# Final normalisation and output store of the last stage, with the last block's closing product split by columns, and an earlier load for the third adapter's preparation

A Trainium2 kernel in Tile, reviewed for correctness before it was run.

## The reference

~~~python
import numpy as np
import jax
import jax.numpy as jnp
def _softmax(x, axis=-1):
    return jax.nn.softmax(x, axis=axis)
def _gelu(x):
    return jax.nn.gelu(x, approximate=True)
def _silu(x):
    return jax.nn.silu(x)
def _sigmoid(x):
    return jax.nn.sigmoid(x)
def _layernorm(x, axis=-1, eps=1e-05):
    m = jnp.mean(x, axis=axis, keepdims=True)
    v = jnp.var(x, axis=axis, keepdims=True)
    return (x - m) / jnp.sqrt(v + eps)
def _scatter_add(tgt, idx, src, axis=0):
    return tgt.at[idx].add(src)
def _segment_sum(src, seg, n):
    return jax.ops.segment_sum(src, seg, n)
kernel_name = 'mk_seq_postln_d2_jaxref_r4_9bc4da'
def setup_inputs(seed: int=0):
    np.random.seed(seed)
    _w = jnp.asarray
    def _L0_attn_setup():
        import jax, jax.numpy as jnp
        import numpy as np
        BLOCK_H = 32
        BLOCK_W = 32
        N_FEAT = 1024
        K_FEAT = 1024
        key = jax.random.key(seed)
        k1, k2, k3 = jax.random.split(key, 3)
        data = jax.random.normal(k1, (4, 256, K_FEAT), dtype=jnp.float32)
        weight = jax.random.normal(k2, (N_FEAT, K_FEAT), dtype=jnp.float32) * 0.02
        nb, kb = (N_FEAT // BLOCK_H, K_FEAT // BLOCK_W)
        block_pattern = jax.random.randint(k3, (nb, kb), 0, 2, dtype=jnp.int32)
        mask = jnp.repeat(jnp.repeat(block_pattern, BLOCK_H, axis=0), BLOCK_W, axis=1)
        return {'data': data, 'weight': weight, 'mask': mask}
    _L0_attn_in = _L0_attn_setup()
    def _L0_ffn_setup():
        import jax, jax.numpy as jnp
        import numpy as np
        LORA_RANK = 16
        LORA_ALPHA = 16
        LORA_SCALE = LORA_ALPHA / LORA_RANK
        key = jax.random.key(seed)
        k1, k2, k3, k4, k5 = jax.random.split(key, 5)
        B, S, D_IN, D_OUT, N_LORA, R = (8, 512, 1024, 1024, 3, LORA_RANK)
        std = 1.0 / np.sqrt(D_IN)
        x = jax.random.normal(k1, (B, S, D_IN), dtype=jnp.float32)
        weight = jax.random.truncated_normal(k2, -3.0, 3.0, (D_OUT, D_IN), dtype=jnp.float32) * std
        bias = jax.random.normal(k3, (D_OUT,), dtype=jnp.float32) * 0.01
        lora_A = jax.random.normal(k4, (N_LORA, R, D_IN), dtype=jnp.float32) * std
        lora_B = jax.random.normal(k5, (N_LORA, D_OUT, R), dtype=jnp.float32) * 0.02
        lora_start_indices = jnp.arange(4, dtype=jnp.int64) * 2
        return {'x': x, 'weight': weight, 'bias': bias, 'lora_A': lora_A, 'lora_B': lora_B, 'lora_start_indices': lora_start_indices}
    _L0_ffn_in = _L0_ffn_setup()
    def _L1_attn_setup():
        import jax, jax.numpy as jnp
        import numpy as np
        DEPTH, DIM, DFF, VOCAB = (4, 128, 512, 1024)
        EPS = 1e-05
        def layernorm(x, w, b):
            mu = jnp.mean(x, axis=-1, keepdims=True)
            var = jnp.mean((x - mu) ** 2, axis=-1, keepdims=True)
            return (x - mu) * jax.lax.rsqrt(var + EPS) * w + b
        def sconv(x, phazor_c, last_conv_c):
            B, L, D = x.shape
            r = jnp.abs(phazor_c)
            p = jnp.tanh(r) * jnp.exp(1j * jnp.angle(phazor_c))
            prog = p[None, :] ** jnp.arange(L, dtype=jnp.float32)[:, None]
            filt_fft = jnp.fft.fft(prog, n=2 * L, axis=0)
            x_fft = jnp.fft.fft(x.astype(jnp.complex64), n=2 * L, axis=1)
            conv = jnp.fft.ifft(filt_fft[None] * x_fft, axis=1)[:, :L]
            conv = conv + last_conv_c[None, None, :] * prog[None] * p[None, None, :]
            return conv.real.astype(x.dtype)
        def _forward(x, Win, bin, ln1_w, ln1_b, phz_re, phz_im, lc_re, lc_im, sc_lin, ln2_w, ln2_b, W1, b1, W2, b2, lnl_w, lnl_b, Wout, bout):
            h = jnp.einsum('blv,dv->bld', x, Win) + bin
            def body(h, p):
                l1w, l1b, pr, pi, lr, li, scl, l2w, l2b, w1, b1_, w2, b2_ = p
                y = jax.nn.silu(layernorm(h, l1w, l1b))
                y = sconv(y, pr + 1j * pi, lr + 1j * li)
                h = h + y * scl
                y = layernorm(h, l2w, l2b)
                y = jax.nn.silu(jnp.einsum('bld,fd->blf', y, w1) + b1_)
                y = jnp.einsum('blf,df->bld', y, w2) + b2_
                return (h + y, None)
            xs = (ln1_w, ln1_b, phz_re, phz_im, lc_re, lc_im, sc_lin, ln2_w, ln2_b, W1, b1, W2, b2)
            h, _ = jax.lax.scan(body, h, xs)
            h = layernorm(h, lnl_w, lnl_b)
            return jnp.einsum('bld,vd->blv', h, Wout) + bout
        key = jax.random.key(seed)
        ks = jax.random.split(key, 20)
        f32 = jnp.float32
        inp = {}
        inp['x'] = jax.random.normal(ks[0], (2, 1024, VOCAB), dtype=f32)
        inp['Win'] = jax.random.normal(ks[1], (DIM, VOCAB), dtype=f32) * VOCAB ** (-0.5)
        inp['bin'] = jnp.zeros((DIM,), f32)
        inp['ln1_w'] = jnp.ones((DEPTH, DIM), f32)
        inp['ln1_b'] = jnp.zeros((DEPTH, DIM), f32)
        ang = 2 * np.pi * jnp.arange(DIM, dtype=f32) / DIM
        mag = jnp.abs(jax.random.normal(ks[2], (DEPTH, DIM), dtype=f32))
        inp['phz_re'] = mag * jnp.cos(ang)[None]
        inp['phz_im'] = mag * jnp.sin(ang)[None]
        inp['lc_re'] = jax.random.normal(ks[3], (DEPTH, DIM), dtype=f32)
        inp['lc_im'] = jax.random.normal(ks[4], (DEPTH, DIM), dtype=f32)
        inp['sc_lin'] = jnp.ones((DEPTH, DIM), f32)
        inp['ln2_w'] = jnp.ones((DEPTH, DIM), f32)
        inp['ln2_b'] = jnp.zeros((DEPTH, DIM), f32)
        inp['W1'] = jax.random.normal(ks[5], (DEPTH, DFF, DIM), dtype=f32) * DIM ** (-0.5)
        inp['b1'] = jnp.zeros((DEPTH, DFF), f32)
        inp['W2'] = jax.random.normal(ks[6], (DEPTH, DIM, DFF), dtype=f32) * DFF ** (-0.5)
        inp['b2'] = jnp.zeros((DEPTH, DIM), f32)
        inp['lnl_w'] = jnp.ones((DIM,), f32)
        inp['lnl_b'] = jnp.zeros((DIM,), f32)
        inp['Wout'] = jax.random.normal(ks[7], (VOCAB, DIM), dtype=f32) * DIM ** (-0.5)
        inp['bout'] = jnp.zeros((VOCAB,), f32)
        return inp
    _L1_attn_in = _L1_attn_setup()
    def _L1_ffn_setup():
        import jax, jax.numpy as jnp
        import numpy as np
        IMAGE_START_POS = 34
        Q_START = IMAGE_START_POS + 144 + 1
        Q_END = -1
        LORA_ALPHA = 32
        LORA_RANK = 16
        SCALING = LORA_ALPHA / LORA_RANK
        key = jax.random.key(seed)
        ks = jax.random.split(key, 7)
        B_, S, D, O, E, R = (4, 512, 1024, 1024, 8, LORA_RANK)
        s = 0.02
        return {'x': jax.random.normal(ks[0], (B_, S, D), jnp.float32), 'W': jax.random.normal(ks[1], (O, D), jnp.float32) * s, 'b': jax.random.normal(ks[2], (O,), jnp.float32) * s, 'A': jax.random.normal(ks[3], (E, R, D), jnp.float32) * s, 'B': jax.random.normal(ks[4], (E, O, R), jnp.float32) * s, 'router_W': jax.random.normal(ks[5], (E, D), jnp.float32) * s, 'router_b': jax.random.normal(ks[6], (E,), jnp.float32) * s}
    _L1_ffn_in = _L1_ffn_setup()
    _d = {'L0_attn_data': _L0_attn_in['data'], 'L0_attn_weight': _L0_attn_in['weight'], 'L0_attn_mask': _L0_attn_in['mask'], 'L0_ffn_weight': _L0_ffn_in['weight'], 'L0_ffn_bias': _L0_ffn_in['bias'], 'L0_ffn_lora_A': _L0_ffn_in['lora_A'], 'L0_ffn_lora_B': _L0_ffn_in['lora_B'], 'L0_ffn_lora_start_indices': _L0_ffn_in['lora_start_indices'], 'L1_attn_Win': _L1_attn_in['Win'], 'L1_attn_bin': _L1_attn_in['bin'], 'L1_attn_ln1_w': _L1_attn_in['ln1_w'], 'L1_attn_ln1_b': _L1_attn_in['ln1_b'], 'L1_attn_phz_re': _L1_attn_in['phz_re'], 'L1_attn_phz_im': _L1_attn_in['phz_im'], 'L1_attn_lc_re': _L1_attn_in['lc_re'], 'L1_attn_lc_im': _L1_attn_in['lc_im'], 'L1_attn_sc_lin': _L1_attn_in['sc_lin'], 'L1_attn_ln2_w': _L1_attn_in['ln2_w'], 'L1_attn_ln2_b': _L1_attn_in['ln2_b'], 'L1_attn_W1': _L1_attn_in['W1'], 'L1_attn_b1': _L1_attn_in['b1'], 'L1_attn_W2': _L1_attn_in['W2'], 'L1_attn_b2': _L1_attn_in['b2'], 'L1_attn_lnl_w': _L1_attn_in['lnl_w'], 'L1_attn_lnl_b': _L1_attn_in['lnl_b'], 'L1_attn_Wout': _L1_attn_in['Wout'], 'L1_attn_bout': _L1_attn_in['bout'], 'L1_ffn_W': _L1_ffn_in['W'], 'L1_ffn_b': _L1_ffn_in['b'], 'L1_ffn_A': _L1_ffn_in['A'], 'L1_ffn_B': _L1_ffn_in['B'], 'L1_ffn_router_W': _L1_ffn_in['router_W'], 'L1_ffn_router_b': _L1_ffn_in['router_b']}
    _x0 = _d['L0_attn_data']
    _d['L0_attn_data'] = jax.random.normal(jax.random.fold_in(jax.random.key(seed), 1), (4, 1024, 1024), dtype=_x0.dtype)
    del _x0
    return _d
def reference(L0_attn_data, L0_attn_weight, L0_attn_mask, L0_ffn_weight, L0_ffn_bias, L0_ffn_lora_A, L0_ffn_lora_B, L0_ffn_lora_start_indices, L1_attn_Win, L1_attn_bin, L1_attn_ln1_w, L1_attn_ln1_b, L1_attn_phz_re, L1_attn_phz_im, L1_attn_lc_re, L1_attn_lc_im, L1_attn_sc_lin, L1_attn_ln2_w, L1_attn_ln2_b, L1_attn_W1, L1_attn_b1, L1_attn_W2, L1_attn_b2, L1_attn_lnl_w, L1_attn_lnl_b, L1_attn_Wout, L1_attn_bout, L1_ffn_W, L1_ffn_b, L1_ffn_A, L1_ffn_B, L1_ffn_router_W, L1_ffn_router_b):
    def _L0_attn_ref(data, weight, mask):
        import jax, jax.numpy as jnp
        import numpy as np
        BLOCK_H = 32
        BLOCK_W = 32
        N_FEAT = 1024
        K_FEAT = 1024
        N, K = weight.shape
        nb, kb = (N // BLOCK_H, K // BLOCK_W)
        block_mask = mask.reshape(nb, BLOCK_H, kb, BLOCK_W).astype(jnp.float32).sum(axis=(1, 3)) > 0
        elem_mask = jnp.repeat(jnp.repeat(block_mask, BLOCK_H, axis=0), BLOCK_W, axis=1)
        w_masked = weight * elem_mask.astype(weight.dtype)
        out = jnp.einsum('bsk,nk->bsn', data, w_masked)
        return out
    def _L0_ffn_ref(x, weight, bias, lora_A, lora_B, lora_start_indices):
        import jax, jax.numpy as jnp
        import numpy as np
        LORA_RANK = 16
        LORA_ALPHA = 16
        LORA_SCALE = LORA_ALPHA / LORA_RANK
        y = jnp.einsum('bsd,od->bso', x, weight) + bias
        B = x.shape[0]
        seg = jnp.searchsorted(lora_start_indices, jnp.arange(B), side='right') - 1
        adapter_idx = jnp.clip(seg - 1, 0, lora_A.shape[0] - 1)
        A = lora_A[adapter_idx]
        Bw = lora_B[adapter_idx]
        lo = jnp.einsum('bsr,bor->bso', jnp.einsum('bsd,brd->bsr', x, A), Bw) * LORA_SCALE
        use_lora = (seg > 0)[:, None, None]
        return y + jnp.where(use_lora, lo, jnp.zeros((), dtype=y.dtype))
    def _L1_attn_ref(x, Win, bin, ln1_w, ln1_b, phz_re, phz_im, lc_re, lc_im, sc_lin, ln2_w, ln2_b, W1, b1, W2, b2, lnl_w, lnl_b, Wout, bout):
        import jax, jax.numpy as jnp
        import numpy as np
        DEPTH, DIM, DFF, VOCAB = (4, 128, 512, 1024)
        EPS = 1e-05
        def layernorm(x, w, b):
            mu = jnp.mean(x, axis=-1, keepdims=True)
            var = jnp.mean((x - mu) ** 2, axis=-1, keepdims=True)
            return (x - mu) * jax.lax.rsqrt(var + EPS) * w + b
        def sconv(x, phazor_c, last_conv_c):
            B, L, D = x.shape
            r = jnp.abs(phazor_c)
            p = jnp.tanh(r) * jnp.exp(1j * jnp.angle(phazor_c))
            prog = p[None, :] ** jnp.arange(L, dtype=jnp.float32)[:, None]
            filt_fft = jnp.fft.fft(prog, n=2 * L, axis=0)
            x_fft = jnp.fft.fft(x.astype(jnp.complex64), n=2 * L, axis=1)
            conv = jnp.fft.ifft(filt_fft[None] * x_fft, axis=1)[:, :L]
            conv = conv + last_conv_c[None, None, :] * prog[None] * p[None, None, :]
            return conv.real.astype(x.dtype)
        def _forward(x, Win, bin, ln1_w, ln1_b, phz_re, phz_im, lc_re, lc_im, sc_lin, ln2_w, ln2_b, W1, b1, W2, b2, lnl_w, lnl_b, Wout, bout):
            h = jnp.einsum('blv,dv->bld', x, Win) + bin
            def body(h, p):
                l1w, l1b, pr, pi, lr, li, scl, l2w, l2b, w1, b1_, w2, b2_ = p
                y = jax.nn.silu(layernorm(h, l1w, l1b))
                y = sconv(y, pr + 1j * pi, lr + 1j * li)
                h = h + y * scl
                y = layernorm(h, l2w, l2b)
                y = jax.nn.silu(jnp.einsum('bld,fd->blf', y, w1) + b1_)
                y = jnp.einsum('blf,df->bld', y, w2) + b2_
                return (h + y, None)
            xs = (ln1_w, ln1_b, phz_re, phz_im, lc_re, lc_im, sc_lin, ln2_w, ln2_b, W1, b1, W2, b2)
            h, _ = jax.lax.scan(body, h, xs)
            h = layernorm(h, lnl_w, lnl_b)
            return jnp.einsum('bld,vd->blv', h, Wout) + bout
        return _forward(x, Win, bin, ln1_w, ln1_b, phz_re, phz_im, lc_re, lc_im, sc_lin, ln2_w, ln2_b, W1, b1, W2, b2, lnl_w, lnl_b, Wout, bout)
    def _L1_ffn_ref(x, W, b, A, B, router_W, router_b):
        import jax, jax.numpy as jnp
        import numpy as np
        IMAGE_START_POS = 34
        Q_START = IMAGE_START_POS + 144 + 1
        Q_END = -1
        LORA_ALPHA = 32
        LORA_RANK = 16
        SCALING = LORA_ALPHA / LORA_RANK
        x_q = x[:, Q_START:Q_END, :]
        q = x_q.mean(axis=1)
        logits = q @ router_W.T + router_b
        routing = jax.nn.softmax(logits, axis=-1)
        base = x @ W.T + b
        t = jnp.einsum('bsd,erd->bser', x, A)
        lora = jnp.einsum('bser,eor,be->bso', t, B, routing) * SCALING
        return base + lora
    x = L0_attn_data
    x = _layernorm(x + _L0_attn_ref(x, L0_attn_weight, L0_attn_mask), axis=-1)
    x = _layernorm(x + _L0_ffn_ref(x, L0_ffn_weight, L0_ffn_bias, L0_ffn_lora_A, L0_ffn_lora_B, L0_ffn_lora_start_indices), axis=-1)
    x = _layernorm(x + _L1_attn_ref(x, L1_attn_Win, L1_attn_bin, L1_attn_ln1_w, L1_attn_ln1_b, L1_attn_phz_re, L1_attn_phz_im, L1_attn_lc_re, L1_attn_lc_im, L1_attn_sc_lin, L1_attn_ln2_w, L1_attn_ln2_b, L1_attn_W1, L1_attn_b1, L1_attn_W2, L1_attn_b2, L1_attn_lnl_w, L1_attn_lnl_b, L1_attn_Wout, L1_attn_bout), axis=-1)
    x = _layernorm(x + _L1_ffn_ref(x, L1_ffn_W, L1_ffn_b, L1_ffn_A, L1_ffn_B, L1_ffn_router_W, L1_ffn_router_b), axis=-1)
    return x
_drawn_inputs = setup_inputs
def setup_inputs(seed=0):
    import zlib
    import numpy as np
    out = dict(_drawn_inputs(seed))
    spreads = {'L1_attn_bin': (0.0, 0.1),
     'L1_attn_ln1_w': (1.0, 0.2),
     'L1_attn_ln1_b': (0.0, 0.1),
     'L1_attn_sc_lin': (1.0, 0.2),
     'L1_attn_ln2_w': (1.0, 0.2),
     'L1_attn_ln2_b': (0.0, 0.458),
     'L1_attn_b1': (0.0, 0.268),
     'L1_attn_b2': (0.0, 0.1),
     'L1_attn_lnl_w': (1.0, 0.2),
     'L1_attn_lnl_b': (0.0, 0.1),
     'L1_attn_bout': (0.0, 0.1)}
    factors = {'L0_ffn_bias': 4.804,
     'L1_attn_lc_im': 2.891,
     'L1_ffn_b': 3.719,
     'L1_ffn_router_W': 4.211,
     'L1_ffn_router_b': 64.0}
    for name, (base, spread) in spreads.items():
        noise = np.random.default_rng([zlib.crc32(name.encode()), seed]).standard_normal(out[name].shape)
        drawn = base * np.exp(spread * noise) if base else spread * noise
        out[name] = jnp.asarray(drawn.astype(out[name].dtype))
    for name, factor in factors.items():
        out[name] = (out[name] * factor).astype(out[name].dtype)
    return out
~~~

## The kernel before

This version passed the check below.

Parts that the change does not touch are left out, as marked.

~~~python
from contextlib import ExitStack
from functools import partial
import concourse.bass as bass
import concourse.tile as tile
from concourse import mybir
from concourse._compat import with_exitstack
from concourse.bass import ds
from concourse.masks import make_identity
F32 = mybir.dt.float32
I32 = mybir.dt.int32
AF = mybir.ActivationFunctionType
ALU = mybir.AluOpType
AX = mybir.AxisListType
PSUM = bass.MemoryType.PSUM
P = 128
NB = 4
S = 1024
D = 1024
NT = NB * S // P
TB = S // P
KC = D // P
HF = 512
BLK = 32
# ... lines 24 to 27 left out
Q_START, Q_STOP = 179, S - 1
DEPTH, DIM, DFF = 4, 128, 512
FC = DFF // P
EPS = 1e-5
U = 512
NU = NB * S // U
PRODUCT = 3.7
HU = U // 2
LAYER = 13
SHORT = 12
AHEAD = 7
_NAMES = ["ln1_w", "ln1_b", "phz_re", "phz_im", "lc_re", "lc_im", "sc_lin", "ln2_w", "ln2_b", "b2"]
COL = {n: i * DEPTH for i, n in enumerate(_NAMES)}
# ... lines 41 to 44 left out
NCOL = COL["bin"] + 3
# ... lines 46 to 71 left out
):
    nc = tc.nc
    A, G = nc.scalar, nc.gpsimd
    class InOrder:
        def __init__(self, engine):
            self.engine, self.last = engine, None
        def follow(self, ins):
            if self.last is not None:
                tc.add_manual_dep(
# ... lines 81 to 94 left out
    V, T = InOrder(nc.vector), InOrder(nc.tensor)
    NR0 = N_LORA * R0
    NR1 = N_EXP * R1
    const = ctx.enter_context(tc.tile_pool(name="const", bufs=1))
    small = ctx.enter_context(tc.tile_pool(name="small", bufs=2))
    sb = ctx.enter_context(tc.tile_pool(name="sb", bufs=1))
# ... lines 101 to 116 left out
    blocks = const.tile([P, P], F32, name="blocks")
# ... lines 118 to 120 left out
    ones = const.tile([P, P], F32, name="ones")
    G.memset(ones, 1.0)
    avg_d = const.tile([P, 32], F32, name="avg_d")
    G.memset(avg_d, 1.0 / D)
    avg_c = const.tile([P, 32], F32, name="avg_c")
    G.memset(avg_c, 1.0 / DIM)
    eps = const.tile([P, 1], F32, name="eps")
    G.memset(eps, EPS)
    ident = const.tile([P, P], F32, name="ident")
    make_identity(nc, ident)
    cen = const.tile([P, P], F32, name="cen")
    par = const.tile([P, NCOL], F32, name="par")
    def col(name, i=0):
        return par[:, COL[name] + i : COL[name] + i + 1]
    def cols(name, n=DEPTH):
        return par[:, COL[name] : COL[name] + n]
    rad = const.tile([P, DEPTH], F32, name="rad")
    g1i = const.tile([P, DEPTH], F32, name="g1i")
    g2i = const.tile([P, DEPTH], F32, name="g2i")
    b1c = const.tile([P, DEPTH * FC], F32, name="b1c")
    b2c = const.tile([P, DEPTH], F32, name="b2c")
    binc = const.tile([P, 1], F32, name="binc")
    bias1c = const.tile([P, KC], F32, name="bias1c")
    boutc = const.tile([P, KC], F32, name="boutc")
    csc = const.tile([P, DEPTH, P], F32, name="csc")
    sel = const.tile([P, NB], F32, name="sel")
    pick = const.tile([P, NB], I32, name="pick")
    own = const.tile([P, N_EXP], F32, name="own")
    rw = const.tile([P, KC, N_EXP], F32, name="rw")
    rb = const.tile([P, N_EXP], F32, name="rb")
    def big(name, shape, tag, bufs):
        return sb.tile(shape, F32, name=name, tag=tag, bufs=bufs)
# ... lines 153 to 160 left out
    def block(name, shape):
        return big(name, shape, "blk", 5)
    def c4(name):
        return big(name, [P, D], "c4", 2)
    def rank(name):
        return big(name, [P, D], "rank", 2)
    stp = ctx.enter_context(tc.tile_pool(name="ps_st", bufs=1, space=PSUM))
    mmp = ctx.enter_context(tc.tile_pool(name="ps_mm", bufs=4, space=PSUM))
    pcp = ctx.enter_context(tc.tile_pool(name="ps_pc", bufs=2, space=PSUM))
    stats = stp.tile([P, 2, HU], F32, name="stats")
    def stat(tag, n):
        return stats[:, ("sd", "sc").index(tag), :n]
    accp = ctx.enter_context(tc.tile_pool(name="ps_acc", bufs=1, space=PSUM))
    def bank():
        return mmp.tile([P, U], F32, name="mm", tag="mm")
    def spot(name):
        return pcp.tile([P, U], F32, name=name, tag="pc")
    def centre_total(w):
        rs = small.tile([P, 1], F32, name="crow", tag="crow", bufs=4)
# ... lines 180 to 186 left out
    def rstd_rows(sums, n, avg, tag):
# ... lines 188 to 194 left out
        sd = small.tile([P, S // 4], F32, name="sd", tag=tag, bufs=1)
# ... lines 196 to 228 left out
    def right_sums(lo, hi, out):
        for k in range(1, 5):
            right_sum(k, lo, hi, out)
    def halves(w):
        if isinstance(w, list):
            return w
# ... lines 235 to 242 left out
    def centre_cols(dst, src, tot):
        m = small.tile([P, 1], F32, name="mcol")
# ... lines 245 to 247 left out
    def x_tiles():
        return [k8("xT", [P, U // P, 4, P]) for _ in range(2)]
    def product(ps, lhs, rhs, n):
        for c in range(n):
            T.matmul(ps, lhsT=lhs(c), rhs=rhs(c), start=(c == 0), stop=(c == n - 1))
# ... lines 253 to 262 left out
    def put_in(lo, hi, pieces, pe, dve):
# ... lines 264 to 274 left out
        return at
    def later(n, piece):
        put(clock[0] + n, piece)
    taken = set()
# ... lines 279 to 290 left out
    def tick():
        for piece in plan.pop(clock[0], ()):
            piece()
        clock[0] += 1
    def square_in(z, bias, ssum, start):
        s3 = ssum.rearrange("p (t n) -> p t n", n=HU)
        kw = {} if bias is None else dict(bias=bias)
# ... lines 298 to 308 left out
    def z_tiles():
        return [k8("z1", [P, 2, 4, HU]) for _ in range(2)]
    def t_tiles(shape):
        return [k8("tt", [P, 2] + shape) for _ in range(2)]
    def moving(z, t):
        return (z[0][0], t[0][1], t[0][0], t[1][0], z[1][1], z[1][0], t[1][1])
    def t_out(t, cs=None):
        o = [t[0][:, 0], t[0][:, 1], t[1][:, 0], t[1][:, 1]]
        return o if cs is None else [a[:, cs, :] for a in o]
    def streamed(q):
        def weight(p, i):
            w = block("wq", [P, 4, HU])
            nc.sync.dma_start(w, q[SLOTS0[i], p])
            return lambda c, o: w[:, c, ds(o * P, P)]
        return weight
    def on_chip(parts):
        def weight(p, i):
            return lambda c, o: parts[SLOTS0[i]][c][:, ds(p * HU + o * P, P)]
        return weight
    IN_ORDER = [(p, i) for p in range(2) for i in range(7)]
    def project(weight, ops, z, after, early=None, order=IN_ORDER):
        for p, i in order:
            cs = ds(2 * p, 2)
            c11, c12 = z[0][:, 0, cs, :], z[0][:, 1, cs, :]
            c21, c22 = z[1][:, 0, cs, :], z[1][:, 1, cs, :]
            w = weight(p, i)
            ps = bank().rearrange("p (o n) -> p o n", n=HU)
            for o in range(2):
                product(ps[:, o, :], lambda c: w(c, o), ops[i], 4)
            if i == 0:
                A.copy(c11, ps)
            elif i == 1:
                V.tensor_tensor(c21, ps, c11, ALU.add)
            elif i == 2:
                V.tensor_tensor(c12, ps, c21, ALU.add)
            elif i == 3:
                V.tensor_tensor(c22, ps, c12, ALU.add)
                V.tensor_tensor(c21, ps, c21, ALU.add)
            elif i == 4:
                V.tensor_tensor(c12, ps, c12, ALU.add)
            elif i == 5:
                V.tensor_tensor(c11, ps, c11, ALU.add)
            else:
                V.tensor_tensor(c21, ps, c21, ALU.add)
            if early:
                early(p, i)
# ... lines 355 to 358 left out
    def load_x(g):
# ... lines 360 to 376 left out
        return [
            (lambda a: lambda c: a[:, :, c, :])(a) for a in moving(quarter, [[k[:, 0], k[:, 1]] for k in t])
        ]
    def mixed(z, t):
        q = [[z[j][:, h] for h in range(2)] for j in range(2)]
        return [
            (lambda a: lambda c: a[:, c, :])(a) for a in moving(q, [[k[:, 0], k[:, 1]] for k in t])
        ]
    def stage0(ops):
        ssum, z, t = big("ssum", [P, U], "ssum", 2), z_tiles(), t_tiles([4, HU])
        norm = {}
        def after(p, j):
            for c in range(2 * p, 2 * p + 2):
                square_in(z[j][:, :, c, :], None, ssum, p == 0 and j == 0 and c == 0)
        def early(p, i):
            cs = ds(2 * p, 2)
            lo, hi = ([z[j][:, h, cs, :] for h in range(2)] for j in range(2))
            for k in {4: (3,), 5: (1, 2), 6: (4,)}.get(i, ()):
                right_sum(k, lo, hi, t_out(t, cs))
        project(streamed(a0q_s), ops, z, after, early)
        later_rows(1, lambda: norm.update(rs=norm_rows(ssum)))
        return mixed(z, t), norm
    def finish_ln(at, name, z, ssum, bias, then):
        st = {}
        def rows():
            st["rs"] = norm_rows(ssum)
        def part(j):
            for c in range(2 * j, 2 * j + 2):
                rs = st["rs"]
                r = rs if len(z[c].shape) == 2 else rs.rearrange("p (t n) -> p t n", n=HU)
                V.scalar_tensor_tensor(z[c], z[c], bias[:, c : c + 1], r, ALU.add, ALU.mult)
            then(j)
        later_rows(at, rows)
        for j in range(4):
            todo[name, j] = partial(part, j)
    def stage1(g, ops, norm, weight, *order):
        ssum = big("ssum", [P, U], "ssum", 2)
        z = [whole("z2", [P, 2, 4, HU]) for _ in range(2)]
        def after(p, j):
            r4 = norm["rs"].rearrange("p (t o n) -> p t o n", o=1, n=HU)
            r4 = r4.to_broadcast([P, 2, 2, HU])
            y = z[j][:, :, ds(2 * p, 2), :]
            V.tensor_tensor(y, y, r4, ALU.mult)
            for c in range(2 * p, 2 * p + 2):
                k = 4 * j + c
                square_in(z[j][:, :, c, :], bias1c[:, k : k + 1], ssum, k == 0)
        project(weight, ops, z, after, None, *order)
        chunks = [z[c // 4][:, :, c % 4, :] for c in range(KC)]
        def finished(j):
            if j % 2:
                nc.sync.dma_start(x2_s[g][j // 2], z[j // 2])
        def into():
            if g % 2 == 0:
                hs[g // 2] = big("h", [P, S], "h", 2)
            win = c4("win")
            nc.sync.dma_start(win, win_s.rearrange("p c n -> p (c n)"))
            ps = bank()
            product(
                ps.rearrange("p (t n) -> p t n", n=HU),
                lambda c: win[:, ds(c * DIM, DIM)], lambda c: chunks[c], KC,
            )
            A.activation(hs[g // 2][:, ds((g % 2) * U, U)], ps, AF.Identity, bias=binc)
        finish_ln(1 if g else 3, ("stage 1", g), chunks, ssum, bias1c, finished)
        later(8 if g < NU - 1 else 7, into)
    def leave(g):
        st, z = {}, {}
        def load(o):
            if o == 0:
                st["w"] = c4("wout")
                nc.sync.dma_start(st["w"], wout_s)
            if g % 2 == 0:
# ... lines 448 to 452 left out
            nc.sync.dma_start(
                y.rearrange("p (t n) -> p t n", n=HU), x2_s[g][o // 4][:, :, o % 4, :]
            )
            z[o] = y
        def piece(o):
            if o == 0:
                st["sum"] = big("ssum", [P, U], "ssum", 2)
            y = z[o]
            ps = product(
                bank(), lambda _: st["w"][:, ds(o * P, P)],
                lambda _: hs[g // 2][:, ds((g % 2) * U, U)], 1,
            )
            V.tensor_tensor(y, ps, y, ALU.add)
            square_in(
                y.rearrange("p (t n) -> p t n", n=HU), boutc[:, o : o + 1], st["sum"], o == 0
            )
            if o == KC - 1:
                finish_ln(2, ("leave", g), z, st["sum"], boutc, done)
        def done(j):
            if g % 2 == 0 and j == 0:
                qs[g // 2] = small.tile([P, 2, KC], F32, name="qs", tag="qs")
            lo, hi = ((Q_START, U), (0, Q_STOP - U))[g % 2]
            for c in range(2 * j, 2 * j + 2):
                for i in range(2):
                    nc.sync.dma_start(
                        x3_s[g][:, i, c // 4, :, c % 4, :],
                        z[c][:, ds(i * HU, HU)].rearrange("p (m n) -> p m n", n=P),
                    )
                junk = big("sq", [P, U], "sq", 2)
                A.activation(
                    junk[:, lo:hi], z[c][:, lo:hi], AF.Identity,
                    accum_out=qs[g // 2][:, g % 2, c : c + 1],
                )
        return [partial(load, o) for o in range(KC)], [partial(piece, o) for o in range(KC)]
    def route(qs):
        q = small.tile([P, KC, 1], F32, name="q", tag="q")
# ... lines 489 to 491 left out
        qr = small.tile([P, KC, N_EXP], F32, name="qr", tag="qr")
        V.tensor_tensor(qr, rw, q.to_broadcast([P, KC, N_EXP]), ALU.mult)
        qe = small.tile([P, N_EXP], F32, name="qe", tag="qe")
        V.tensor_reduce(qe, qr.rearrange("p c e -> p e c"), AX.X, ALU.add)
        return qe
    def exps(qe):
        lg = stat("sd", N_EXP)
        T.matmul(lg, lhsT=ones, rhs=qe, start=True, stop=True)
        e = small.tile([P, N_EXP], F32, name="e", tag="e")
        V.tensor_tensor(e, lg, rb, ALU.add)
        mx = small.tile([P, 1], F32, name="mx", tag="mx")
        V.tensor_reduce(mx, e, AX.X, ALU.max)
        V.tensor_scalar(e, e, mx, None, ALU.subtract)
        A.activation(e, e, AF.Exp)
        return e
    def weights(e):
        tot = small.tile([P, 1], F32, name="tot", tag="tot")
        V.tensor_reduce(tot, e, AX.X, ALU.add)
        V.reciprocal(tot, tot)
        V.tensor_tensor(e, e, own, ALU.mult)
        mine = small.tile([P, 1], F32, name="mine", tag="mine")
        V.tensor_reduce(mine, e, AX.X, ALU.add)
        g = small.tile([P, 1], F32, name="gate", tag="gate")
        V.tensor_scalar(g, mine, tot, LORA_SCALE1, ALU.mult, ALU.mult)
        return g
    def load_x3(g, i, at):
        first = (g, i) == (0, 0)
        if i or first:
            x = big("x3", [P, 2, 2, 4, P], *(("pair", 2) if first else ("k8", 8)))
            x = [x[:, j] for j in range(2)]
        else:
            x = [block("x3", [P, 2, 4, P]) for _ in range(2)]
        for j in range(2):
            nc.sync.dma_start(x[j], x3_s[g][:, i, j])
        if first:
            s12, s4 = (rank("s").rearrange("p (m c n) -> p m c n", m=2, c=4) for _ in range(2))
        else:
            s12, s4 = (block("s", [P, 2, 4, P]) for _ in range(2))
        lo, hi = ([x[j][:, m] for m in range(2)] for j in range(2))
        out = (s12[:, 0], s12[:, 1], x[0][:, 1], s4[:, 0])
        for k in range(1, 5):
            put(at + (k > 2), partial(left_sum, k, lo, hi, out))
        return (x[0][:, 0], s12[:, 1], s12[:, 0], x[0][:, 1], s4[:, 0], x[1][:, 0], x[1][:, 1])
    def stage3(g, i, ops, wq, bias3):
        z = whole("z4", [P, 2, D]) if g or i else pair("z4")
        (c11, c12), (c21, c22) = (halves(z[:, m, :]) for m in range(2))
        bl, br = halves(bias3)
        st = small.tile([P, 2, 2], F32, name="st4", tag="st4", bufs=4)
        def squares(m, n):
            sq = big("sq", [P, U], "sq", 2)
            A.activation(
                sq, z[:, m, ds(n * HF, HF)], AF.Square, accum_out=st[:, m, n : n + 1]
            )
        for k in range(7):
            ps = product(bank(), lambda c: ops[k][:, c, :], lambda c: wq(k, c), 4)
            if k == 0:
                V.tensor_tensor(c11, ps, bl, ALU.add)
                V.tensor_tensor(c12, ps, br, ALU.add)
            elif k == 1:
                V.tensor_tensor(c12, ps, c12, ALU.add)
                V.tensor_tensor(c21, ps, c11, ALU.add)
            elif k == 2:
                V.tensor_tensor(c12, ps, c12, ALU.add)
            elif k == 3:
                V.tensor_tensor(c22, ps, c12, ALU.add)
                squares(1, 1)
                V.tensor_tensor(c21, ps, c21, ALU.add)
            elif k == 4:
                V.tensor_tensor(c12, ps, c12, ALU.add)
                squares(0, 1)
            elif k == 5:
                V.tensor_tensor(c11, ps, c11, ALU.add)
                squares(0, 0)
            else:
                V.tensor_tensor(c21, ps, c21, ALU.add)
                squares(1, 0)
            add_squares()
            tick()
        r = small.tile([P, 2], F32, name="r4", tag="r4", bufs=3)
        def spread4(m):
            V.tensor_scalar(st[:, m, 1:2], st[:, m, 1:2], 1.0 / D, EPS, ALU.mult, ALU.add)
            A.activation(
                r[:, m : m + 1], st[:, m, 0:1], AF.Sqrt, bias=st[:, m, 1:2], scale=1.0 / D
            )
        def finish(m):
            rm = r[:, m : m + 1]
            V.reciprocal(rm, rm)
            V.tensor_scalar(z[:, m, :], z[:, m, :], rm, None, ALU.mult)
            nc.sync.dma_start(out_d[ds(g * U + (2 * i + m) * P, P), :], z[:, m, :])
        for m in range(2):
            later(0, partial(spread4, m))
            later(1 + m, partial(finish, m))
    def merge(w_of, ka, kb, n, gate, sums, q, tiles=None, keep=None, rows=None):
        st = {}
        def start():
            st["a"], st["b"] = aT, b = rank("aT"), rank("b")
            for t, k in ((aT, ka), (b, kb)):
                if rows is None:
                    nc.sync.dma_start(t, lo_s[k])
                else:
                    G.indirect_dma_start(
                        out=t, out_offset=None, in_=lo_s[k][:NR0, :],
                        in_offset=bass.IndirectOffsetOnAxis(ap=rows, axis=0),
                        bounds_check=NR0 - 1,
                    )
            V.tensor_scalar(b, b, gate(), None, ALU.mult)
        def four(c):
            st[c] = w_of(c)
            if c > 1 and not keep:
                operands(c - 2)
            out = []
            for k in range(4):
                i, j = divmod(k, 2)
                out.append(product(
                    spot("mm") if i else bank(),
                    lambda _: st["a"][ds(32 * k, n), ds((4 * i + c) * P, P)],
                    lambda _: st["b"][ds(32 * k, n), ds(j * HF, HF)], 1,
                ))
            for k in range(4):
                i, j = divmod(k, 2)
                w = halves(st[c][i])[j]
                V.tensor_tensor(w, w, out[k], ALU.add)
            if c == 3 or keep:
                operands(c)
            else:
                put(clock[0] + 1, partial(operands, c))
        def add(c, i, js):
            if c not in st:
                if c > 1 and q is not None:
                    operands(c - 2)
                st[c] = w_of(c)
            for j in js:
                ps = product(
                    bank(), lambda _: st["a"][:, ds((4 * i + c) * P, P)],
                    lambda _: st["b"][:, ds(j * HF, HF)], 1,
                )
                w = halves(st[c][i])[j]
                V.tensor_tensor(w, w, ps, ALU.add)
            if i and 1 in js and q is not None:
                if c == 3 or keep:
                    operands(c)
                else:
                    put(clock[0] + 1, partial(operands, c))
        def operands(c):
# ... lines 636 to 639 left out
            out = tiles(c) if tiles else [half_tile("s") for _ in range(3)]
            x, y = halves(w[0]), halves(w[1])
            sums(x, y, (out[0], out[1], x[1], out[2]))
            if keep:
                keep(c, (*x, *y, *out))
            store_operands(q, (*x, *y, *out), c, nc.sync.dma_start)
        if rows is not None:
            return start, [partial(four, c) for c in range(4)]
        return start, [
# ... lines 649 to 655 left out
    def sequence(b, at, layer, ahead):
# ... lines 657 to 661 left out
        def square(j):
            st[j, "sq"] = sq = t_tile("csq")
            A.activation(sq, h_of(j), AF.Square)
        def rows(j):
            sd, seg = rstd_rows(st[j, "sq"], HF, avg_c, "sc")
            st[j, "y"] = rs = t_tile("crs")
            spread(rs, sd, seg)
        def tables_in(l, j):
            for k, (name, src) in enumerate((("ct", ct_s), ("sn", sn_s))):
                st[j, k] = t = big(name, [P, HF], name, 2)
                nc.sync.dma_start(t, src[l][:, ds(j * HF, HF)])
# ... lines 673 to 678 left out
        def first(l, j):
            normed(j)
            y = st[j, "y"]
            A.activation(y, y, AF.Silu, bias=col("ln1_b", l), scale=col("ln1_w", l))
        def scan(l, j, k):
            y = st[j, "y"]
# ... lines 685 to 690 left out
            if j == 0:
                st["end", k] = end = small.tile([P, 1], F32, name="end", tag=f"end{k}")
# ... lines 693 to 699 left out
        def convolved(l, j):
            cv = spot("cv")
            T.matmul(cv, lhsT=csc[:, l, :], rhs=st[j, "out", 0], start=True, stop=True)
            V.tensor_tensor(h_of(j), h_of(j), cv, ALU.add)
            square(j)
        def forward(l, j, step):
            if step == 0:
                st["o"] = accp.tile([P, HF], F32, name="o2", tag="o2")
            for f in range(2 * step - 2, 2 * step):
                if f >= 0:
                    T.matmul(
                        st["o"], lhsT=st["mw"][:, ds(DFF + f * DIM, DIM)], rhs=st[f, "a"],
                        start=(f == 0), stop=(f == FC - 1),
                    )
            for f in range(2 * step, 2 * step + 2):
                if f < FC:
                    a = spot("a_ps")
                    T.matmul(
                        a, lhsT=st["mw"][:, ds(f * P, P)], rhs=st[j, "y"],
                        start=True, stop=True,
                    )
                    st[f, "a"] = s = big("a_sb", [P, HF], "a_sb", 4)
                    A.activation(s, a, AF.Silu, bias=b1c[:, l * FC + f : l * FC + f + 1])
            if step == 2:
                h = h_of(j)
                V.scalar_tensor_tensor(h, st["o"], b2c[:, l : l + 1], h, ALU.add, ALU.add)
# ... lines 726 to 756 left out
    def adapt1(b, w_of=None, *keep):
        return merge(
            w_of or partial(reload, a1_s), 0, 1, R0, lambda: sel[:, b : b + 1],
            left_sums, a1q_s[b], *keep, rows=pick[:, b : b + 1],
        )
# ... lines 762 to 779 left out
    def last_sum(k, c):
        (x, y), i = last_w[c], (0, 1, None, 2)[k - 1]
        if i is not None and c == 0:
            s3.append(k8("s", [P, 4, HF]))
        t = [s[:, c, :] for s in s3] + [None] * (3 - len(s3))
        right_sum(k, x, y, (t[0], t[1], x[1], t[2]))
    def adapt3(b, lo, hi):
# ... lines 787 to 791 left out
        def share():
            st["gate"] = weights(st["e"])
        gate = lambda: st["gate"]
        if b < NB - 1:
            start, pieces = merge(
                partial(reload, a3_s), 2, 3, NR1, gate, right_sums, a3q_s[b]
            )
        else:
            start, pieces = merge(
                lambda c: last_w[c], 2, 3, NR1, gate, right_sums, None
            )
        put(lo, logits, 0.0, 0.8)
# ... lines 804 to 808 left out
        else:
            put_in(lo + 4, hi, pieces, 0.9, 0.7)
            for k in range(1, 5):
                for c in range(4):
                    put(hi - 1 + 2 * k - 2 + c // 2, partial(last_sum, k, c), 0.0, 0.7)
    for k in range(28 * NU):
        g, n = divmod(k, 28)
        stage, i = n // 14, n % 7
# ... lines 817 to 836 left out
    for b in range(NB):
# ... lines 838 to 857 left out
        adapt3(b, gate, hi)
    def prep_lora(a_d, b_d, ka, kb, n, queue, place):
        st = {}
        def load():
# ... lines 862 to 879 left out
    starts = small.tile([P, 4], I32, name="starts", bufs=1)
    braw = small.tile([2 * KC, P], F32, name="braw", bufs=1)
    bcol = small.tile([P, 2 * KC], F32, name="bcol", bufs=1)
# ... lines 883 to 890 left out
    def which():
        startf = small.tile([P, 4], F32, name="startf", bufs=1)
        V.tensor_copy(startf, starts)
        row = small.tile([P, 1], I32, name="row", bufs=1)
        G.iota(row, pattern=[[0, 1]], base=0, channel_multiplier=1)
        V.tensor_scalar(row, row, R0 - 1, None, ALU.bitwise_and)
        rowf = small.tile([P, 1], F32, name="rowf", bufs=1)
        V.tensor_copy(rowf, row)
        le = small.tile([P, NB, 4], F32, name="le", bufs=1)
        for b in range(NB):
            V.tensor_scalar(le[:, b, :], startf, float(b), None, ALU.is_le)
        cnt = small.tile([P, NB], F32, name="cnt", bufs=1)
# ... lines 903 to 925 left out
    for n, c in enumerate(chunks0):
        mk = sb.tile(
# ... lines 928 to 949 left out
    first.append(accp.tile([P, HF], F32, name="mm", tag="o2"))
    rows, sums = {}, {}
    def rows_of(n):
        if n < KC:
            rows[n] = small.tile([P, D // BLK], F32, name="rows", tag="rows")
# ... lines 955 to 961 left out
    def total_of(w, c):
        V.tensor_tensor(w[:, ds(c * P, P)], w[:, ds(c * P, P)], ident, ALU.add)
        return centre_total(w)
    def take_away(w, total, more=0.0):
        V.tensor_scalar(total, total, -1.0 / D, -more / D, ALU.mult, ALU.add)
        A.activation(w, w, AF.Identity, bias=total)
    def kept(n, sums):
        keep = small.tile([P, D // BLK, 1], F32, name="keep", tag="keep")
# ... lines 970 to 1065 left out
    add_squares()
    t1 = t_tiles([4, HU])
    quarter = [[z1[j][:, h] for h in range(2)] for j in range(2)]
    right_sums(quarter[0], quarter[1], t_out(t1))
    clock[0] = 14
    norm1 = {}
    later(1, lambda: norm1.update(rs=norm_rows(ssum0)))
    def columns():
        tot = stat("sd", KC)
        T.matmul(tot, lhsT=ones, rhs=bcol[:, :KC], start=True, stop=True)
        cp = stat("sc", DEPTH + 1)
        T.matmul(cp[:, :1], lhsT=cen, rhs=cols("bin", 1), start=True, stop=True)
        T.matmul(cp[:, 1:], lhsT=cen, rhs=cols("b2"), start=True, stop=True)
        V.tensor_copy(binc, cp[:, :1])
        V.tensor_copy(b2c, cp[:, 1:])
# ... lines 1081 to 1083 left out
    def win_load():
        wins["raw"] = win = c4("win_raw")
        nc.sync.dma_start(win.rearrange("p (c n) -> p c n", n=DIM), win_d)
    def win_work():
        win3 = wins["raw"].rearrange("p (c n) -> p c n", n=DIM)
        wr = small.tile([P, KC, 1], F32, name="wr", bufs=1)
# ... lines 1090 to 1095 left out
    def operands0(c):
        w = w0p[c]
        x = halves(w[:, 0, :])
        if c % 2:
            out = [big("s", [P, HF], "t", 4) for _ in range(3)]
        else:
            s12, s4 = rank("s"), rank("s")
            out = halves(s12) + [s4[:, :HF]]
        left_sums(x, halves(w[:, 1, :]), (out[0], out[1], x[1], out[2]))
        store_operands(a0q_s, (*x, *halves(w[:, 1, :]), *out), c, nc.sync.dma_start)
    for c in range(4):
        put(15 + 2 * c, partial(operands0, c), 0.0, 2.8)
    def enter(g, ops, rs):
        stage1(g, ops, rs, streamed(a1q_s[g // 2]))
    def mw_prep(l):
        def load():
            V.tensor_scalar(csc[:, l, :], cen, col("sc_lin", l), None, ALU.mult)
            st["mw"] = mw = c4("mw_raw")
            nc.sync.dma_start(mw[:, :DFF], mw1_d[l])
            nc.sync.dma_start(mw[:, DFF:].rearrange("p (f n) -> p f n", n=DIM), mw2_d[l])
        def work():
# ... lines 1117 to 1128 left out
            mr = small.tile([P, FC, 1], F32, name="mr")
# ... lines 1130 to 1135 left out
    def wout_prep():
        def load():
            st["wo"] = wo = c4("wout_raw")
            nc.sync.dma_start(wo, wout_d)
        def work():
# ... lines 1141 to 1149 left out
            st["total"] = centre_total(wo)
            later(1, work_more)
        def work_more():
            wo = st["wo"]
# ... lines 1154 to 1160 left out
    NLV = 10
    LOW = 6
    pc = small.tile([P, DEPTH, NLV], F32, name="pc", bufs=1)
    ps = small.tile([P, DEPTH, NLV], F32, name="ps", bufs=1)
    def new(tag, bufs=None):
        return small.tile([P, DEPTH], F32, name=tag, tag=tag, bufs=bufs)
# ... lines 1167 to 1178 left out
    def lengths():
        re, im = cols("phz_re"), cols("phz_im")
        t0, t1 = new("t0"), new("t1")
        V.tensor_scalar(t0, re, -1.0, None, ALU.mult)
# ... lines 1183 to 1187 left out
        V.tensor_scalar(ms, pm, 1e-30, None, ALU.max)
        V.reciprocal(ms, ms)
        V.tensor_tensor(pa, re, ms, ALU.mult)
        V.tensor_tensor(pb, im, ms, ALU.mult)
# ... lines 1192 to 1195 left out
        V.tensor_tensor(pq, pq, z, ALU.add)
        A.activation(pn, pq, AF.Sqrt)
    def angles():
        inv = new("inv", 1)
        V.reciprocal(inv, pn)
        V.tensor_tensor(inv, inv, pq, ALU.mult)
        V.tensor_tensor(pn, pn, inv, ALU.add)
        V.tensor_scalar(pn, pn, 0.5, None, ALU.mult)
        V.reciprocal(inv, pn)
        V.tensor_tensor(pc[:, :, 0], pa, inv, ALU.mult)
        V.tensor_tensor(ps[:, :, 0], pb, inv, ALU.mult)
# ... lines 1207 to 1209 left out
    def double(k):
        c0, s0, c1, s1 = pc[:, :, k - 1], ps[:, :, k - 1], pc[:, :, k], ps[:, :, k]
        w, v = new("w"), new("v")
        V.tensor_tensor(w, s0, s0, ALU.mult)
        V.tensor_tensor(v, c0, c0, ALU.mult)
        V.tensor_tensor(c1, v, w, ALU.subtract)
        V.scalar_tensor_tensor(s1, c0, 2.0, s0, ALU.mult, ALU.mult)
        unit(c1, s1)
    def before_first():
        w, v = new("w"), new("v")
        V.tensor_tensor(w, pc[:, :, 0], cols("lc_re"), ALU.mult)
        V.tensor_tensor(v, ps[:, :, 0], cols("lc_im"), ALU.mult)
        V.tensor_tensor(g1i, w, v, ALU.subtract)
        w, v = new("w"), new("v")
        V.tensor_tensor(w, pc[:, :, 0], cols("lc_im"), ALU.mult)
        V.tensor_tensor(v, ps[:, :, 0], cols("lc_re"), ALU.mult)
        V.tensor_tensor(w, w, v, ALU.add)
        V.tensor_scalar(g2i, w, -1.0, None, ALU.mult)
# ... lines 1228 to 1246 left out
    def high(l, k):
        if k == LOW:
            tab["ct"], tab["sn"] = (
                [big(n, [P, HF], n, 2) for _ in range(2)] for n in ("ct", "sn")
            )
            for i, n in enumerate(("ct", "sn")):
                V.tensor_copy(tab[n][0][:, : 1 << LOW], tab["low"][i][:, l, :])
        ct, sn = tab["ct"], tab["sn"]
        n = 1 << k
        ck, sk = pc[:, l, k : k + 1], ps[:, l, k : k + 1]
        lo = ds(0, n)
        hi, j = (ds(n, n), 0) if n < HF else (lo, 1)
        w1t, w2t = (big("wt", [P, HF], "a_sb", 4) for _ in range(2))
        V.tensor_scalar(w1t[:, :n], sn[0][:, lo], sk, None, ALU.mult)
        V.tensor_scalar(w2t[:, :n], ct[0][:, lo], sk, None, ALU.mult)
        V.scalar_tensor_tensor(
            ct[j][:, hi], ct[0][:, lo], ck, w1t[:, :n], ALU.mult, ALU.subtract
        )
        V.scalar_tensor_tensor(
            sn[j][:, hi], sn[0][:, lo], ck, w2t[:, :n], ALU.mult, ALU.add
        )
        if k == NLV - 1:
            for j in range(2):
                G.dma_start(ct_s[l][:, ds(j * HF, HF)], ct[j])
                G.dma_start(sn_s[l][:, ds(j * HF, HF)], sn[j])
    def experts():
        G.memset(own, 1.0)
        G.affine_select(
            out=own, in_=own, compare_op=ALU.is_ge, fill=0.0,
            base=0, pattern=[[-R1, N_EXP]], channel_multiplier=1,
        )
        G.affine_select(
            out=own, in_=own, compare_op=ALU.is_ge, fill=0.0,
            base=R1 - 1, pattern=[[R1, N_EXP]], channel_multiplier=-1,
        )
        nc.sync.dma_start(rw, rw_d)
        nc.sync.dma_start(rb, rb_d.partition_broadcast(P))
    put(15, experts)
    put_in(
        16, 55,
        [lengths, angles] + [partial(double, k) for k in range(1, NLV)] + [before_first]
        + [partial(low, k) for k in range(LOW)]
        + [partial(high, l, k) for l in range(DEPTH) for k in range(LOW, NLV)],
        0.0, 1.7,
    )
    def last_prep():
        for step in prep_lora(a3_d, b3_d, 2, 3, NR1, nc.sync, partial(spot, "aTp")):
            step()
        b3r = c4("b3r")[:1, :]
        nc.sync.dma_start(b3r, bias3_d)
        centre_rows(b3r, D)
        G.dma_start(bias3_s, b3r)
    for n, (load, work) in enumerate([mw_prep(l) for l in range(DEPTH)] + [wout_prep()]):
        put(35 + 5 * n, load)
        put(39 + 5 * n, work)
    put(68, last_prep)
    for c in range(4):
        w3 = {}
        def load(w3=w3, c=c):
            w = pair("w")
            w3["w"] = [w[:, i, :] for i in range(2)]
            for i in range(2):
                nc.sync.dma_start(w3["w"][i], w3_d[ds((4 * i + c) * P, P), :])
        def total(i, w3=w3, c=c):
            w3[i] = total_of(w3["w"][i], 4 * i + c)
        def centre(i, w3=w3, c=c):
            take_away(w3["w"][i], w3[i])
            G.dma_start(a3_s[4 * i + c], w3["w"][i])
        put(70 + 5 * c, load)
        for i in range(2):
            put(74 + 5 * c + i, partial(total, i), 0.0, 0.3)
            put(75 + 5 * c + i, partial(centre, i), 0.0, 0.2)
    nxt = load_x(1)
    first_two = sorted(IN_ORDER, key=lambda k: k[1] > 0)
    stage1(0, mixed(z1, t1), norm1, on_chip(own1), first_two)
    ops, rs = stage0(nxt)
    nxt = load_x(2)
    enter(1, ops, rs)
    for g in range(2, NU):
        ops, rs = stage0(nxt)
        if g + 1 < NU:
            nxt = load_x(g + 1)
        else:
            first_x3 = []
            later(9, lambda: first_x3.extend(load_x3(0, 0, clock[0] + 1)))
        enter(g, ops, rs)
    bias3 = c4("bias3")
    nc.sync.dma_start(bias3, bias3_s.partition_broadcast(P))
    def load_w3(b):
        if b == NB - 1:
            return last_operand
        wq = []
        for k in range(7):
            w = k8("w3q", [P, 4, HF])
            nc.sync.dma_start(w, a3q_s[b][SLOTS1[k]])
            wq.append(w)
        return lambda k, c: wq[k][:, c, :]
    pairs = [(g, i) for g in range(NU) for i in range(2)]
    ops = first_x3
    for n, (g, i) in enumerate(pairs):
        if n % 4 == 0:
            wq = load_w3(g // 2)
        now = ops
        if n + 1 < len(pairs):
            ops = load_x3(*pairs[n + 1], clock[0] + 2)
        stage3(g, i, now, wq, bias3)
    while plan:
        tick()
# ... lines 1355 to 1388 left out
def kernel(**inputs):
# ... lines 1390 to 1393 left out
    args = [
        nc.dram_tensor(n, a.shape, mybir.dt.from_np(a.dtype), kind="ExternalInput").ap()
        for n, a in arrays.items()
    ]
    args.append(nc.dram_tensor("out_0_dram", (NB * S, D), F32, kind="ExternalOutput").ap())
# ... lines 1399 to 1403 left out
~~~

## The change

The change shortens the tail of the kernel. In the last block of stage 3 the seventh product is computed in two column halves, so that row group 0 is normalised and stored while the second half still runs, and each final store is shared between the Vector and Scalar engines and two DMA queues. The helpers that turn the square sums into a reciprocal deviation and write the output move to the top of `stage3` so that the last block can call them early. The preparation of the third adapter is divided into a load at tick 66 and the work at tick 70, so that its input DMAs are hidden.

~~~diff
--- before.py
+++ after.py
@@ -536,14 +536,53 @@
         z = whole("z4", [P, 2, D]) if g or i else pair("z4")
         (c11, c12), (c21, c22) = (halves(z[:, m, :]) for m in range(2))
         bl, br = halves(bias3)
         st = small.tile([P, 2, 2], F32, name="st4", tag="st4", bufs=4)
-        def squares(m, n):
+        last = (g, i) == (NU - 1, 1)
+        r = small.tile([P, 2], F32, name="r4", tag="r4", bufs=3)
+        if last:
+            more = small.tile([P, 1], F32, name="more", bufs=1)
+        def squares(m, n, cols=slice(0, HF), out=None):
             sq = big("sq", [P, U], "sq", 2)
             A.activation(
-                sq, z[:, m, ds(n * HF, HF)], AF.Square, accum_out=st[:, m, n : n + 1]
-            )
+                sq[:, cols], z[:, m, ds(n * HF, HF)][:, cols], AF.Square,
+                accum_out=st[:, m, n : n + 1] if out is None else out,
+            )
+        def spread4(m):
+            V.tensor_scalar(st[:, m, 1:2], st[:, m, 1:2], 1.0 / D, EPS, ALU.mult, ALU.add)
+            A.activation(
+                r[:, m : m + 1], st[:, m, 0:1], AF.Sqrt, bias=st[:, m, 1:2], scale=1.0 / D
+            )
+        def finish(m):
+            rm = r[:, m : m + 1]
+            V.reciprocal(rm, rm)
+            out = out_d[ds(g * U + (2 * i + m) * P, P), :]
+            if last:
+                c0, c1 = halves(z[:, m, :])
+                V.tensor_scalar(c0, c0, rm, None, ALU.mult)
+                A.activation(c1, c1, AF.Identity, scale=rm)
+                nc.sync.dma_start(out[:, :HF], c0)
+                A.dma_start(out[:, HF:], c1)
+            else:
+                V.tensor_scalar(z[:, m, :], z[:, m, :], rm, None, ALU.mult)
+                nc.sync.dma_start(out, z[:, m, :])
+        def last_product():
+            for n, out in enumerate((more, None)):
+                cols = slice(n * HU, (n + 1) * HU)
+                ps = product(
+                    bank()[:, cols], lambda c: ops[6][:, c, :], lambda c: wq(6, c)[:, cols], 4
+                )
+                V.tensor_tensor(c21[:, cols], ps, c21[:, cols], ALU.add)
+                squares(1, 0, cols, out)
+                if n == 0:
+                    V.tensor_tensor(st[:, 1, 1:2], st[:, 1, 1:2], more, ALU.add)
+                    finish(0)
+            spread4(1)
+            finish(1)
         for k in range(7):
+            if last and k == 6:
+                last_product()
+                break
             ps = product(bank(), lambda c: ops[k][:, c, :], lambda c: wq(k, c), 4)
             if k == 0:
                 V.tensor_tensor(c11, ps, bl, ALU.add)
                 V.tensor_tensor(c12, ps, br, ALU.add)
@@ -561,27 +600,15 @@
                 squares(0, 1)
             elif k == 5:
                 V.tensor_tensor(c11, ps, c11, ALU.add)
                 squares(0, 0)
+                if last:
+                    later(0, partial(spread4, 0))
             else:
                 V.tensor_tensor(c21, ps, c21, ALU.add)
                 squares(1, 0)
             add_squares()
             tick()
-        r = small.tile([P, 2], F32, name="r4", tag="r4", bufs=3)
-        def spread4(m):
-            V.tensor_scalar(st[:, m, 1:2], st[:, m, 1:2], 1.0 / D, EPS, ALU.mult, ALU.add)
-            A.activation(
-                r[:, m : m + 1], st[:, m, 0:1], AF.Sqrt, bias=st[:, m, 1:2], scale=1.0 / D
-            )
-        def finish(m):
-            rm = r[:, m : m + 1]
-            V.reciprocal(rm, rm)
-            V.tensor_scalar(z[:, m, :], z[:, m, :], rm, None, ALU.mult)
-            nc.sync.dma_start(out_d[ds(g * U + (2 * i + m) * P, P), :], z[:, m, :])
-        for m in range(2):
-            later(0, partial(spread4, m))
-            later(1 + m, partial(finish, m))
     def merge(w_of, ka, kb, n, gate, sums, q, tiles=None, keep=None, rows=None):
         st = {}
         def start():
             st["a"], st["b"] = aT, b = rank("aT"), rank("b")
@@ -1288,19 +1315,25 @@
         + [partial(low, k) for k in range(LOW)]
         + [partial(high, l, k) for l in range(DEPTH) for k in range(LOW, NLV)],
         0.0, 1.7,
     )
+    lora3 = prep_lora(a3_d, b3_d, 2, 3, NR1, nc.sync, partial(spot, "aTp"))
+    def last_load():
+        lora3[0]()
+        tiles3["b"] = b3r = c4("b3r")[:1, :]
+        nc.sync.dma_start(b3r, bias3_d)
+    tiles3 = {}
     def last_prep():
-        for step in prep_lora(a3_d, b3_d, 2, 3, NR1, nc.sync, partial(spot, "aTp")):
-            step()
-        b3r = c4("b3r")[:1, :]
-        nc.sync.dma_start(b3r, bias3_d)
+        lora3[1]()
+        lora3[2]()
+        b3r = tiles3["b"]
         centre_rows(b3r, D)
         G.dma_start(bias3_s, b3r)
     for n, (load, work) in enumerate([mw_prep(l) for l in range(DEPTH)] + [wout_prep()]):
         put(35 + 5 * n, load)
         put(39 + 5 * n, work)
-    put(68, last_prep)
+    put(66, last_load)
+    put(70, last_prep)
     for c in range(4):
         w3 = {}
         def load(w3=w3, c=c):
             w = pair("w")
~~~

## The check

The check is the build for the chip, then a run in the instruction-level simulator with its race detector on. The run must end, and the outputs must be finite and agree with the reference within bounds. The ways it can end:

A. it passes
B. a data race: two accesses to the same memory (SBUF, PSUM or DRAM) that nothing orders, a PSUM bank conflict among them
C. a semaphore race: a wait that different increments can meet, or an increment or clear that is not ordered with a wait and can change what the wait sees
D. deadlock or hang: instructions wait on each other for ever, whether the build finds the cycle, the simulator stops, or the run times out
E. NaN or inf turns up in an output or on the way
F. wrong values: finite, but they differ from the reference by more than the check allows
G. a read of memory that was never written or still holds another tile's data, or an access out of bounds
H. the build refuses the kernel: no space, an operand or instruction that the hardware rules do not allow, or a check of the builder such as low-precision accumulation
I. the chip stops the program with an error

## The review, before the run

**Who writes the output.** This comes first because the change moves the only code that stores to `out_d`. Before, `stage3` ended for every block with `for m in range(2): later(0, partial(spread4, m)); later(1 + m, partial(finish, m))`. The diff removes that loop along with the old definitions of `spread4` and `finish`.

The new calls are these:
- `later(0, partial(spread4, 0))`, under `if last:` in the `k == 5` branch.
- `finish(0)`, `spread4(1)` and `finish(1)`, all inside `last_product`.
- `last_product()`, called only under `if last and k == 6`.

For a block that is not the last, the `k == 6` branch does `V.tensor_tensor(c21, ps, c21, ALU.add)` and `squares(1, 0)`, then `add_squares()` and `tick()`, and the function ends. Nothing schedules `spread4` or `finish`. The `else:` arm in `finish`, with `nc.sync.dma_start(out, z[:, m, :])`, cannot be reached.

In numbers: `NU = 4 * 1024 / 512 = 8`, so `pairs` has 16 entries, and `last` holds for `(7, 1)` alone. That block stores two groups of 128 rows, rows 3840 to 4095. The other 15 blocks leave rows 0 to 3839 of `out_0_dram` without a writer. `stage3` is shown whole, and no other shown line stores to `out_d`. The final `while plan: tick()` cannot help, because nothing was put in the plan for those blocks. Never-written memory holds NaN in the simulator, so 15/16 of the output should be NaN.

**Last block, row group 0.** `squares(0, 1)` runs at `k == 4` and `squares(0, 0)` at `k == 5`. `spread4(0)` is put at the current clock and is popped by the `tick()` of the same trip. `finish(0)` comes after it, so `r[:, 0:1]` is written before the reciprocal. Safe.

**Last block, row group 1.** `squares(1, 1)` fills `st[:, 1, 1:2]` at `k == 3`. The first column half accumulates into `more`, which is added to `st[:, 1, 1:2]`. The second half writes `st[:, 1, 0:1]`. `spread4(1)` then forms `sqrt(st0/D + (st1 + more)/D + EPS)`, which is the right sum. Each half of `c21` is squared only after its own add. Safe.

**PSUM.** Each half takes its own `bank()`, and the two accumulation groups have their own `start` and `stop`. A 256-column fp32 output fits a 2 KiB bank. Tile orders the reader and the next writer. Safe.

**Split store.** Vector scales `c0` and Scalar scales `c1` with the per-partition `rm`. A per-partition scale is allowed by the Trainium skill's page "ScalarE: Activation LUTs". The two DMAs write disjoint columns. Safe.

**Unused tiles.** `r` is created for all 16 blocks and written in one. A tile takes its slot at its first write, so the other 15 should claim nothing. `st4` tiles are written and released. `more` adds one small column.

**Adapter preparation.** `last_load` at 66 and `last_prep` at 70 keep load before work. `tiles3` is defined before either runs. `b3r` now holds one of the two `c4` slots for about four ticks. The `win` load for group 1 falls near tick 64 and the next near 92, so those do not crowd it. Any `rank` use in `prep_lora` is in lines left out, as is the number of steps it returns. This leaves a small risk of deadlock or a build error.

**Least trusted place:** the end of `stage3` after its `for k in range(7)` loop, where the ordinary blocks used to queue their normalisation and store.

Chances: A 0.01, B 0.01, C 0.005, D 0.03, E 0.82, F 0.06, G 0.03, H 0.03, I 0.005.

Forecast: E

## The result

The version produced NaN or inf.

~~~text
output 0 (4, 1024, 1024): relative error nan (under 2e-2 is asked for); farthest at (0, 0, 0): nan for 14.64558219909668; 3932160 of 4194304 elements are not finite
~~~

## The repair

A later version passed the same check. Against the failing version:

~~~diff
--- before.py
+++ after.py
@@ -602,18 +602,22 @@
                 V.tensor_tensor(c11, ps, c11, ALU.add)
                 squares(0, 0)
                 if last:
                     later(0, partial(spread4, 0))
             else:
                 V.tensor_tensor(c21, ps, c21, ALU.add)
                 squares(1, 0)
             add_squares()
             tick()
+        if not last:
+            for m in range(2):
+                later(0, partial(spread4, m))
+                later(1 + m, partial(finish, m))
     def merge(w_of, ka, kb, n, gate, sums, q, tiles=None, keep=None, rows=None):
         st = {}
         def start():
             st["a"], st["b"] = aT, b = rank("aT"), rank("b")
             for t, k in ((aT, ka), (b, kb)):
                 if rows is None:
                     nc.sync.dma_start(t, lo_s[k])
                 else:
                     G.indirect_dma_start(
~~~

## Why

**The fault.** The earlier `stage3` ended, for every block, with

`for m in range(2):`
`later(0, partial(spread4, m))`
`later(1 + m, partial(finish, m))`

`finish` holds the store to `out_d`. The change moves `spread4` and `finish` up in the function and deletes this loop. The calls that take its place all belong to the last block:
- `later(0, partial(spread4, 0))` stands under `if last:` in the `k == 5` branch.
- `finish(0)`, `spread4(1)` and `finish(1)` stand in `last_product`, which is reached only through `if last and k == 6`.

Any other block runs its seven products, adds into `c21`, calls `squares(1, 0)`, `add_squares()` and `tick()`, and returns. Its `z` tile holds a finished but unscaled sum. No piece in the plan scales or stores it, so the closing `while plan: tick()` has nothing to run for it. The branch with `nc.sync.dma_start(out, z[:, m, :])` is dead code.

**The arithmetic.** `NU` is 4 · 1024 / 512 = 8, and `pairs` holds two entries for each `g`, which makes 16 blocks. `last` is true for `(NU - 1, 1)` alone. Each block stores two groups of `P` rows, 256 rows of 1024 columns. Fifteen blocks without a store leave 15 · 256 · 1024 = 3932160 elements unwritten. The tool reports "3932160 of 4194304 elements are not finite", the same number. The simulator fills never-written memory with NaN, and the comparison finds those NaN values in the output. The element it names, (0, 0, 0), lies in the first block's rows. The other 262144 elements are exactly the last block's 256 rows, and they are finite.

**The repair.** It adds, after the `for k in range(7)` loop,

`if not last:`

with the old scheduling loop under it. Every ordinary block again queues `spread4(m)` at its current clock and `finish(m)` one and two ticks later, so all 16 blocks store their rows. This cures the fault, because it restores the missing work and leaves the comparison alone.

The guard `not last` matters too. Without it the last block would run `spread4` over `st` columns already rewritten and scale `z` a second time (not run).

The repair is the whole difference between the two versions. The column split in `last_product`, the `more` tile, the split store over `nc.sync` and `A`, and the `last_load` and `last_prep` pieces stay as they were and pass the check.

**What is not settled.** The failing run's relative error is nan, so of the last block's rows it says only that they were finite. Their values are vouched for by the repaired version, which computes them with the same lines.

## On a chip

The fault would do harm on a chip as well: no instruction stores rows 0 to 3839, so the output buffer there would keep whatever it held before the run. This rests on the code alone; what such a buffer would hold is not shown, so the symptom need not be NaN.

## The review in hindsight

The review found the fault and chose the right letter. The deciding step was its first: it listed every remaining call of `spread4` and `finish` after the diff, saw that each needs `last`, and concluded "Nothing schedules `spread4` or `finish`" for the other blocks. Counting `pairs` then gave rows 0 to 3839 without a writer and "15/16 of the output should be NaN". The tool's count of 3932160 elements is that fraction to the element.

The lines of the last block that it called safe are unchanged in the version that passed, so the pass bears those verdicts out. The adapter preparation, where it left a small risk of deadlock or a build error, is unchanged as well and passed. Its remark that the `win` loads fall "near tick 64 and the next near 92" is given without a count, but the letter it chose does not hang on it.

## What to carry to other kernels

When a change gives one trip of a loop its own path, list every call of each moved helper and note the condition it stands under. Then check that the ordinary trips still reach it. For a kernel that schedules closures, a helper that a trip neither calls nor queues can build without complaint, as here, and its store for that trip never happens. Count the rows stored over all trips against the shape of the output tensor; here 256 rows of 4096 had a writer.
